# A change to a kernel

A Trainium2 kernel in Tile. Each change is traced through the code before it is run; then its result is given, and at the end why.

## The inputs

From the reference program:

~~~python
kernel_name = 'mk_conv_seq_d2_conv_nchw384_70bf76'
~~~

The reference program's inputs, by name, type and shape:

~~~text
x: float32 [8, 384, 32, 32]
L0_conv_w_qkv: float32 [1152, 384]
L0_conv_b_qkv: float32 [1152]
L0_conv_w_proj: float32 [384, 384]
L0_conv_b_proj: float32 [384]
L0_conv_g1: float32 [384]
L0_conv_beta1: float32 [384]
L0_conv_g2: float32 [384]
L0_conv_beta2: float32 [384]
L0_conv_w_fc1: float32 [1536, 384]
L0_conv_b_fc1: float32 [1536]
L0_conv_w_fc2: float32 [384, 1536]
L0_conv_b_fc2: float32 [384]
L1_conv_dw_w: float32 [384, 1, 7, 7]
L1_conv_dw_b: float32 [384]
L1_conv_ln_w: float32 [384]
L1_conv_ln_b: float32 [384]
L1_conv_w1: float32 [384, 1536]
L1_conv_b1: float32 [1536]
L1_conv_grn_gamma: float32 [1536]
L1_conv_grn_beta: float32 [1536]
L1_conv_w2: float32 [1536, 384]
L1_conv_b2: float32 [384]
~~~

## The kernel

This version passes the check below. Parts that the changes do not touch are left out, as marked.

~~~python
import heapq
from contextlib import ExitStack
import concourse.bass as bass
import concourse.tile as tile
from concourse import mybir
from concourse._compat import with_exitstack
from concourse.masks import make_identity
F32 = mybir.dt.float32
AF = mybir.ActivationFunctionType
ALU = mybir.AluOpType
AX = mybir.AxisListType
P = 128
B, C, H, W = 8, 384, 32, 32
N = H * W
CT = C // P
HEADS, HD = 8, 48
NP = HEADS // 2
HID = 4 * C
HT = HID // P
KS, PAD = 7, 3
HP, WP = H + 2 * PAD, W + 2 * PAD
NH = N // 2
# ... lines 23 to 75 left out
_WIDTHS = [
    ("bqk", 2 * CT), ("bv", NP), ("bproj", CT), ("g1", CT), ("beta1", CT), ("g2", CT), ("beta2", CT),
    ("bfc1", HT), ("bfc2", CT), ("dww", CT * KS * KS), ("dwb", CT), ("lnw", CT), ("lnb", CT),
    ("b1", HT), ("gamma", HT), ("gbeta", HT), ("b2", CT),
# ... lines 80 to 85 left out
class Flow:
    def __init__(self):
        self.now, self.n, self.due, self.inside = 0.0, 0, [], False
    def pe(self, us):
        self.now += us
        if self.inside:
            return
        self.inside = True
        while self.due and self.due[0][0] <= self.now:
            at, _, chain, paced = heapq.heappop(self.due)
            self._step(chain, at, paced)
        self.inside = False
    def _step(self, chain, at, paced):
        wait = next(chain, None)
# ... lines 100 to 111 left out
        for _ in chain:
# ... lines 113 to 130 left out
):
    nc = tc.nc
    PSUM = bass.MemoryType.PSUM
    const = ctx.enter_context(tc.tile_pool(name="const", bufs=1))
    one = ctx.enter_context(tc.tile_pool(name="one", bufs=1))
    two = ctx.enter_context(tc.tile_pool(name="two", bufs=2))
    three = ctx.enter_context(tc.tile_pool(name="three", bufs=3))
    ring = ctx.enter_context(tc.tile_pool(name="ring", bufs=9))
    small = ctx.enter_context(tc.tile_pool(name="small", bufs=4))
    dram = ctx.enter_context(tc.tile_pool(name="dram", bufs=4, space=bass.MemoryType.DRAM))
    ps_s = ctx.enter_context(tc.tile_pool(name="ps_s", bufs=2, space=PSUM))
    ps_o = ctx.enter_context(tc.tile_pool(name="ps_o", bufs=4, space=PSUM))
    flow = Flow()
# ... lines 144 to 149 left out
    def half(h):
        return slice(h * NH, (h + 1) * NH)
    def image_of(t, b):
        return t[b] if isinstance(b, int) else t[bass.ds(b, 1)].rearrange("o c n -> (o c) n")
    def load_x(b, tag, parts=2, engine=nc.sync):
        xt = one.tile([P, CT, N], F32, tag=tag, bufs=2 if tag == "xn" else 1, name=f"{tag}_{b}")
        src = image_of(x, b).rearrange("(c p) n -> p c n", p=P)
        for i in range(parts):
            cols = slice(i * N // parts, (i + 1) * N // parts)
            engine.dma_start(out=xt[:, :, cols], in_=src[:, :, cols])
        return xt
    vec = const.tile([P, NVEC], F32, name="vec")
    wv_sb = const.tile([P, CT, C], F32, name="wv_sb")
    wproj_sb = const.tile([P, CT, C], F32, name="wproj_sb")
    ones = const.tile([P, P], F32, name="ones")
    eps0 = const.tile([P, 1], F32, name="eps0")
# ... lines 166 to 168 left out
    attn = const.tile([P, NP, NH], F32, name="attn")
# ... lines 170 to 173 left out
    bv = const.tile([P, NP], F32, name="bv")
    bout = const.tile([P, CT], F32, name="bout")
    bfc1 = const.tile([P, HT], F32, name="bfc1_f")
    b1 = const.tile([P, HT], F32, name="b1_f")
    b2 = const.tile([P, CT], F32, name="b2_f")
    def col(name, i):
        at, width = VEC[name]
# ... lines 181 to 185 left out
        return ap.rearrange("p (h w) -> p h w", w=W)
    def o_tile(name):
        return ps_o.tile([P, NH], F32, tag="o", name=name)
    def s_tile(name):
        return ps_s.tile([P, N], F32, tag="s", name=name)
    def weighted(dst, part, name, k):
        if k == 0:
            nc.vector.tensor_scalar(dst, part, col(name, 0), None, ALU.mult)
        else:
            nc.vector.scalar_tensor_tensor(dst, part, col(name, k), dst, ALU.mult, ALU.add)
# ... lines 196 to 201 stand in the diff
    class Weights:
        def __init__(self, plan, held=None):
            self.todo = list(plan)
            self.tiles = {}
            self.held, self.owed = held, 0
            for _ in range(9):
                self.load()
        def release(self):
            self.held = None
            owed, self.owed = self.owed, 0
# ... lines 212 to 233 left out
    def plan_fc2(tag):
        return [((f"fc2_{tag}", a), chunk(wfc2, c)) for c, a in enumerate(RAW)]
    def block_of(w, m, k):
        at = ((m - 1) * HT + 4 * (k - 1)) * P
        return w[:, at : at + 4 * P]
    def plan_thirds(name, w, sums):
        plan = []
        for i, form in enumerate(FORMS):
            plain = form[0] == "a"
            plan.append(((name, i), block_of(w, int(form[1]), int(form[2])) if plain else sums[:, i, :]))
# ... lines 244 to 246 left out
    def plan_singly(name, sums):
        return [((name, g, j), sums[:, g, 5 * j : 5 * j + 5, :]) for g in range(sums.shape[1]) for j in range(3)]
# ... lines 249 to 254 left out
    def plan_w2(tag, fast=True):
        if fast:
            return plan_thirds(f"w2_{tag}", w2, s_w2)
        return [((f"w2_{tag}", a), chunk(w2, c)) for c, a in enumerate(RAW)]
    def linear(lhsT, rhs, nk, name):
        ps = ps_s.tile([P, N], F32, tag="s", name=name)
# ... lines 261 to 271 left out
    def linear_half(lhsT, rhs, nk, h, name, bank=o_tile):
        ps = bank(name)[:, :NH]
# ... lines 274 to 294 left out
    def make_thirds(what, src, us, spare):
        steps, thirds[what] = thirds_of(src, spare)
        for step in steps:
            nc.vector.tensor_tensor(*step)
            yield us
    def tiles_by_thirds(weights, wname, g, rhs, c, banks, behind):
        for slot, n in enumerate(SINGLY):
# ... lines 302 to 329 left out
    def accumulate(bank, pairs):
        for k, (lhsT, rhs) in enumerate(pairs):
            nc.tensor.matmul(out=bank, lhsT=lhsT, rhs=rhs, start=k == 0, stop=k == len(pairs) - 1)
# ... lines 333 to 341 left out
    def token_sums(t, name, fold, wait):
        width = t.shape[-1]
        if fold is None:
            total = o_tile(name)[:, :width]
            nc.tensor.matmul(out=total, lhsT=ones, rhs=t, start=True, stop=True)
            flow.pe(U * width / NH)
            return [(total, slice(0, width))]
        rows = [slice(0, 64), slice(64, P)]
        parts = [(fold, slice(0, width))]
        if fold == "columns":
            parts = [(j, slice(j * width // 2, (j + 1) * width // 2)) for j in range(2)]
        for j, cols in parts:
            nc.gpsimd.dma_start(out=t[rows[j], cols], in_=t[rows[1 - j], cols], accum_op=ALU.add)
        yield wait
        totals = []
        for j, cols in parts:
            total = o_tile(f"{name}_{j}")[:, : cols.stop - cols.start]
            for i in rows:
                nc.tensor.matmul(out=total[i, :], lhsT=ones[rows[j], :64], rhs=t[rows[j], cols], start=True, stop=True)
            flow.pe(U * width / NH / 2)
            totals.append((total, cols))
        return totals
    def layernorm(src, dst, h, eps, g, name, switch, spare=None, spaced=False, slow=1.0, fold=None, wait=3.4, gentle=False, late=0, lag=0, fold_squares=True):
        cols = h if isinstance(h, slice) else half(h)
        if isinstance(h, slice):
            h = h.start
        width = cols.stop - cols.start
# ... lines 369 to 371 left out
        else:
            a = one.tile([P, NH], F32, tag="ln_a", name=f"{name}_a{h}")[:, :width]
        nc.vector.tensor_tensor(a, src[:, 0, cols], src[:, 1, cols], ALU.add)
        if gentle:
            yield 1.2
        nc.vector.tensor_tensor(a, a, src[:, 2, cols], ALU.add)
        yield 2.6 * slow
        totals = yield from token_sums(a, f"{name}_sum{h}", fold, wait)
        yield 0.8
        for ct in range(CT):
            for total, part in totals:
                to, of = dst[:, ct, cols][:, part], src[:, ct, cols][:, part]
                nc.vector.scalar_tensor_tensor(to, total, -1.0 / C, of, ALU.mult, ALU.add)
# ... lines 385 to 387 left out
        if not spare:
            squares = [three.tile([P, NH], F32, tag="ln_sq", name=f"{name}_sq{h}_{ct}")[:, :width] for ct in range(CT)]
        for ct in range(CT):
            nc.scalar.activation(squares[ct], dst[:, ct, cols], AF.Square)
# ... lines 392 to 402 left out
        totals = yield from token_sums(squares[0], f"{name}_var{h}", fold, wait)
        yield 0.8
        if not spare:
            rstd = one.tile([P, NH], F32, tag="ln_rstd", name=f"{name}_rstd{h}")[:, :width]
        if switch:
            ln_table()
        for var, part in totals:
            nc.scalar.activation(rstd[:, part], var, AF.Ln, bias=eps, scale=1.0 / C)
        nc.scalar.activation(rstd, rstd, AF.Exp, scale=-0.5)
        yield (2.6 if switch else 1.2) * slow + late
        for ct in range(CT):
# ... lines 414 to 451 left out
    def qk(b, xn, weights=None):
# ... lines 453 to 456 left out
        def finish(i, m, src, cols=slice(0, N)):
            at = i * CT + m
            bias = bqk[:, at : at + 1]
# ... lines 460 to 513 left out
        ps = o_tile(f"v_{b}_{t}")
# ... lines 515 to 526 left out
    def values(b, xn, tiles=range(KT)):
# ... lines 528 to 530 left out
        for ct in range(CT):
# ... lines 532 to 544 left out
    def average(b, qh, m, outs, sums, backs):
# ... lines 546 to 550 left out
        at = (qh * NP + m) * 8
        part = sums[:, at : at + 8]
        rows = attn[HD : HD + 65 : 64, m, :]
# ... lines 554 to 576 left out
    def attention(b, xt, qT, kT, last_tile, ready, first, next_image):
        sums = two.tile([P, 2 * NP * 8], F32, tag="sums", name=f"sums_{b}")
        outs, chains, ps, backs = {}, {}, {}, ({}, {})
# ... lines 580 to 616 left out
        for n in range(len(steps) + 2):
# ... lines 618 to 627 left out
            if n - 2 == len(steps) // 2 + 6:
# ... lines 629 to 638 left out
                ln = layernorm(xt, xn, 0, eps0, "g2", f"ln2_{b}", False, spaced=True, slow=slow, fold=fold, wait=4.5)
# ... lines 640 to 650 left out
    def exact_attention(xt, qT, kT):
# ... lines 652 to 654 left out
        for qt in range(N // P):
            for m in range(NP):
                for j in range(2):
                    q0 = qt * P
                    head = 2 * m + j
                    rows = slice(64 * j, 64 * j + HD)
# ... lines 661 to 695 left out
    def gelu_half(hid, m, h, xn, weights, wname, name, bank=o_tile):
        w = weights.at(wname, m // CM)[:, m % CM * CT : (m % CM + 1) * CT, :]
        ps = linear_half(lambda k: w[:, k, :], lambda k: xn[:, k, :], CT, h, f"{name}_{h}_{m}", bank)
# ... lines 699 to 705 left out
    def pad_half(xt, r, n):
        rows = slice(n * H // 2, (n + 1) * H // 2)
        nc.scalar.copy(inner(r)[:, rows, :], xt[:, r, half(n)].rearrange("p (h w) -> p h w", w=W))
    def first_to_pad(xt, r, n, bank):
        part, own = (image(t) for t in (bank, xt[:, r, half(n)]))
        rows = slice(n * H // 2, (n + 1) * H // 2)
        nc.vector.scalar_tensor_tensor(inner(r)[:, rows, :], part, col("bfc2", r), own, ALU.add, ALU.add)
    def pad_to_x(xt, r, n):
        rows = slice(n * H // 2, (n + 1) * H // 2)
        nc.scalar.copy(image(xt[:, r, half(n)]), inner(r)[:, rows, :])
        yield 0
    def mlp(b, xt, xn, weights, tag, ln, rest, before_fc2=None, behind_ln=None):
# ... lines 718 to 738 left out
        bias = lambda r: col("bfc2", r)
# ... lines 740 to 743 left out
    def by_thirds(xt, pair, e, made, weights, wname, column, done, name, direct=False, last=False):
# ... lines 745 to 750 left out
        def product(pairs, n=None):
# ... lines 752 to 763 left out
        def temporary(key):
            return two.tile([P, NH], F32, tag="r", name=f"{name}_{key}")
        def bias(r, dst, part):
# ... lines 767 to 875 left out
    def inside(dy, dx, y0, y1):
        rows = slice(max(y0, PAD - dy), min(y1, H + PAD - dy))
        return rows, slice(max(0, PAD - dx), min(W, W + PAD - dx))
    def size(dy, dx, y0, y1):
        rows, cols = inside(dy, dx, y0, y1)
        return 120 + (rows.stop - rows.start) * (cols.stop - cols.start)
    def convolution(acc, us, first=(), y0=0, y1=H, ready=tuple(range(CT)), taken=None, helped=0):
        done = [0] * CT
        ct, n = None, 0
# ... lines 885 to 887 left out
        while min(done) < taps:
# ... lines 889 to 896 left out
            rows, cols = inside(dy, dx, y0, y1)
# ... lines 898 to 907 left out
    def help_convolution(acc, us, taken):
        yield 8.0
        for ct in reversed(range(CT)):
            taken[ct] = float("inf")
            for i in TAPS[KS * KS - HELPED :]:
                dy, dx = divmod(i, KS)
                for h in range(2):
# ... lines 915 to 923 left out
                    nc.gpsimd.dma_start(out=acc[:, ct, half(h)], in_=t, accum_op=ALU.add)
                    yield us
# ... lines 926 to 928 left out
    def grn_up(b, weights, tag):
# ... lines 930 to 932 left out
        def gelu(g, r):
            m = g + 4 * (r - 1)
            other_table(y[:, m, :], y[:, m, :], AF.Gelu, bias=b1[:, m : m + 1])
        def square(g, r):
            m = g + 4 * (r - 1)
            nc.scalar.activation(waste, y[:, m, :], AF.Square, accum_out=gx[:, m : m + 1])
        for g in range(HT // CT):
            tiles = {}
            def bank(name):
                name = "x" if name in "jqm" else name
                if name not in tiles:
                    tiles[name] = o_tile(f"h_{b}_{g}_{name}")
                return tiles[name]
            def behind(n):
# ... lines 947 to 949 left out
                elif g and n == 1:
                    square(g - 1, 2)
                elif g and n == 4:
                    square(g - 1, 1)
                elif n == 14:
                    gelu(g, 3)
                elif n == 7:
                    square(g, 3)
# ... lines 958 to 960 left out
        for what in (gelu, square):
# ... lines 962 to 964 left out
    def grn_up_straight(b, acc, weights, tag):
        y = one.tile([P, HT * N], F32, tag="big", name=f"y_{b}").rearrange("p (m n) -> p m n", m=HT)
        gx = small.tile([P, HT], F32, tag="gx", name=f"gx_{b}")
        for i in range(HT // 2):
            raw = weights.at(f"w1_{tag}", i, "A")
            for m, tiles in ((i, (0, 1, 2)), (i + HT // 2, (5, 3, 4))):
                ps = linear(lambda k: raw[:, tiles[k], :], lambda k: acc[:, k, :], CT, f"h_{b}_{m}")
                other_table(y[:, m, :], ps, AF.Gelu, bias=b1[:, m : m + 1])
# ... lines 973 to 975 left out
    def grn_down_straight(b, y, kept, weights, tag, index, todo):
        rows = [r for r, _ in todo]
        res = []
        def load():
            if len(res) < len(todo):
                r, part = todo[len(res)]
                t = three.tile([P, NH], F32, tag="res", bufs=4, name=f"res_{b}_{r}_{part.start}")[:, : part.stop - part.start]
                nc.sync.dma_start(out=t, in_=kept[r * P : (r + 1) * P, part])
                res.append(t)
        for _ in range(3):
            load()
        for n, (r, part) in enumerate(todo):
            keys = RAW[2 * r : 2 * r + 2]
            tiles = [weights.at(f"w2_{tag}", key)[:, k, :] for key in keys for k in range(HT // 2)]
            ps = o_tile(f"o2_{b}_{r}")[:, : part.stop - part.start]
            for k in range(HT):
                nc.tensor.matmul(out=ps, lhsT=tiles[k], rhs=y(k, part), start=(k == 0), stop=(k == HT - 1))
                flow.pe(U * (part.stop - part.start) / NH)
                if k == 2 and rows.index(r) == n and r + 1 in rows:
                    for key in RAW[2 * r + 2 : 2 * r + 4]:
                        scaled(b, weights.at(f"w2_{tag}", key), key, True)
            if r not in rows[n + 1 :]:
# ... lines 998 to 1000 left out
            nc.sync.dma_start(out=image_of(out, index)[r * P : (r + 1) * P, part], in_=res[n])
            load()
    LAST = [slice(i * W, j * W) for i, j in ((0, 13), (13, 22), (22, 32))]
    CUTS = LAST[0].stop, LAST[0].stop + NH
    PIECES = (
        ((0, slice(0, CUTS[0])),),
        ((1, slice(0, LAST[1].stop - CUTS[0])),),
        ((1, slice(LAST[1].stop - CUTS[0], NH)), (0, slice(CUTS[0], NH))),
    )
    def places(y):
# ... lines 1011 to 1014 left out
        first = [t.rearrange("p (m n) -> p m n", n=NH) for t in first]
# ... lines 1016 to 1022 left out
    def last_up(acc, y, n, gx, weights):
        part, wa = LAST[n], f"w1_{B - 1}_{n}"
        for i in range(HT // 2):
            raw = weights.at(wa, i, "A")
            for m, tiles in ((i, (0, 1, 2)), (i + HT // 2, (5, 3, 4))):
                ps = o_tile(f"h_last_{n}_{m}")[:, : part.stop - part.start]
                for k in range(CT):
                    nc.tensor.matmul(
                        out=ps, lhsT=raw[:, tiles[k], :], rhs=acc[:, k, part], start=(k == 0), stop=(k == CT - 1)
                    )
                    flow.pe(U * (part.stop - part.start) / NH)
                at, pieces = 0, []
                for slot, (which, cols) in enumerate(PIECES[n], n):
                    width = cols.stop - cols.start
                    pieces.append((y(m // 2, which)[:, m % 2, cols], ps[:, at : at + width], slot))
                    at += width
                for dst, src, _ in pieces:
                    other_table(dst, src, AF.Gelu, bias=b1[:, m : m + 1])
# ... lines 1041 to 1043 left out
    def grn_scale(b, gx, weights, tag, y=None, wait=6.5):
        other_table(gx, gx, AF.Sqrt)
        yield wait
        ps = o_tile(f"gxsum_{b}")
        nc.tensor.matmul(out=ps[:, :HT], lhsT=ones, rhs=gx, start=True, stop=True)
# ... lines 1049 to 1051 left out
        nc.vector.tensor_scalar(mean, mean, 1.0 / HID, GRN_EPS, ALU.mult, ALU.add)
        nc.vector.reciprocal(mean, mean)
        scale = small.tile([P, HT], F32, tag="gscale", name=f"gscale_{b}")
        nc.vector.scalar_tensor_tensor(scale, gx, mean, columns("gamma"), ALU.mult, ALU.mult)
        nc.vector.tensor_scalar(scale, scale, 1.0, None, ALU.add)
        row_scale[b] = scale
# ... lines 1058 to 1061 left out
        if b == B - 1:
            for i, n in ((0, 1), (0, 0), (2, 0), (4, 0), (2, 1), (4, 1)):
                for m in range(2 * i, 2 * i + 4):
                    t = y(m // 2, n)[:, m % 2, :]
                    if (i, n) == (0, 0):
                        nc.vector.tensor_scalar(t, t, scale[:, m : m + 1], None, ALU.mult)
                    else:
                        nc.scalar.mul(t, t, scale[:, m : m + 1])
            return
        yield 1.5
        for m in range(HT):
            nc.scalar.mul(y[:, m, :], y[:, m, :], scale[:, m : m + 1])
            yield 1.1
    row_scale = {}
    def scaled(b, w, key, spare=False):
# ... lines 1077 to 1082 left out
        nc.vector.tensor_tensor(w, w, factors, ALU.mult)
        return w
    def grn_down_last(y, kept, weights):
# ... lines 1086 to 1088 left out
        for n, parts in enumerate(parts_last(src)):
            at = n * NH
            for part in parts:
                width = part.shape[-1]
                nc.sync.dma_start(out=xt[:, :, at : at + width], in_=part)
                at += width
        yield
        e = [three.tile([P, 2, NH], F32, tag="p", name=f"w2_e_{b}_{i}") for i in range(2)]
        def done(r, n):
            at = n * NH
            for part in parts_last(image_of(out, b)[r * P : (r + 1) * P, :])[n]:
                width = part.shape[-1]
                nc.sync.dma_start(out=part, in_=xt[:, r, at : at + width])
# ... lines 1102 to 1108 left out
    def grn_down(b, y, xt, weights, tag, index):
        e = [three.tile([P, 2, NH], F32, tag="p", name=f"w2_e_{b}_{i}") for i in range(2)]
# ... lines 1111 to 1116 left out
    def after(first, chain, us=0):
        if us:
            yield us
        while first is not None and first.gi_frame is not None:
            yield 1.0
        yield from chain
    def load_wv():
        nc.scalar.dma_start(out=wv_sb, in_=wv.rearrange("p (c o) -> p c o", c=CT))
    def folds(weights):
        t = two.tile([P, NH], F32, tag="r", name="wv_beta1")[:, :C]
        for k in range(CT):
            weighted(t, wv_sb[:, k, :], "beta1", k)
        u = attn.rearrange("p m n -> p (m n)")
        for m in range(HT):
            w = weights.at("fc1_0", m // CM)[:, m % CM * CT : (m % CM + 1) * CT, :]
# ... lines 1132 to 1137 stand in the diff
            column_sums(ps, m, t[:, head * HD : (head + 1) * HD], slice(64 * j, 64 * j + HD))
        for j in range(2):
            rows = slice(64 * j, 64 * j + HD)
            nc.vector.tensor_tensor(bv[rows, :], ps[rows, :NP], columns("bv")[rows, :], ALU.add)
# ... lines 1142 to 1161 stand in the diff
            if quiet:
                yield 1.0
    def sums_singly(w, store, spare):
        shape = store.shape
        t = spare[:, : shape[1] * shape[2] * P].rearrange("p (g n o) -> p g n o", n=shape[2], o=P)
        nc.gpsimd.dma_start(out=t, in_=w.rearrange("p (g n o) -> p g n o", n=shape[2], o=P))
        yield 9.0
        yield from pause()
        r = {n: t[:, :, i, :] for i, n in enumerate(SINGLY)}
        a12, a13, a21, a22, a23, a31, a32, a33 = (r[n] for n in (12, 13, 9, 4, 14, 0, 3, 10))
        def plus(dst, one_, other, op=ALU.add):
            nc.vector.tensor_tensor(dst, one_, other, op)
        def minus(dst, one_, other):
            nc.vector.scalar_tensor_tensor(dst, one_, -1.0, other, ALU.mult, ALU.subtract)
# ... lines 1176 to 1207 left out
        nc.vector.tensor_scalar(r[12], a12, -1.0, None, ALU.mult)
        nc.vector.tensor_scalar(r[14], r[14], -1.0, None, ALU.mult)
        yield 1.0
        nc.gpsimd.dma_start(out=store, in_=t)
    def prepare(weights, aside):
# ... lines 1213 to 1219 left out
        def load_blocks(w, name, *which):
            t = one.tile([P, CT, N], F32, tag="acc", name=name).rearrange("p c n -> p (c n)")
            parts = []
            for j, (m, k) in enumerate(which):
# ... lines 1224 to 1226 left out
        def spare(name):
            return three.tile([P, NH], F32, tag="res", bufs=4, name=name)
        def forms(name, w, store):
# ... lines 1230 to 1243 left out
            nc.vector.scalar_tensor_tensor(y, a11, -1.0, a33, ALU.mult, ALU.subtract)
# ... lines 1245 to 1252 left out
            nc.vector.tensor_scalar(a12, a12, -1.0, None, ALU.mult)
            keep_form(12, a12)
            nc.vector.tensor_scalar(a23, a23, -1.0, None, ALU.mult)
# ... lines 1256 to 1273 left out
            keep_form(1, a32)
        def shift_through_w1():
            for i in range(0, HT // 2, CT):
                t = one.tile([P, CT, N], F32, tag="xn", bufs=2, name=f"w1_lnb_{i}").rearrange("p c n -> p (c n)")
                t = t[:, : CT * 6 * P]
                nc.gpsimd.dma_start(out=t, in_=w1[:, i * 6 * P : (i + CT) * 6 * P])
                t = t.rearrange("p (i a o) -> p i a o", a=6, o=P)
                yield 22.0
                for r, order in enumerate(((0, 1, 2), (5, 3, 4))):
                    dst = t[:, :, order[0], :]
# ... lines 1284 to 1299 stand in the diff
                for s in range(2):
                    nc.gpsimd.dma_start(out=t[:, s], in_=chunk(w2, 2 * r + s).rearrange("p (k o) -> p k o", o=P))
                yield 14.0
                h = HT // 2
                for s in range(2):
                    yield from pause()
                    g = columns("gbeta")[:, s * h : (s + 1) * h].unsqueeze(2).to_broadcast((P, h, P))
                    nc.vector.tensor_tensor(t[:, s], t[:, s], g, ALU.mult)
                    yield 1.0
                yield from pause()
# ... lines 1310 to 1315 left out
                ps = ps_s.tile([P, N], F32, tag="s", name=f"b2_{r}")
                column_sums(ps, 0, t[:, 0, 0, :])
                nc.scalar.activation(b2[:, r : r + 1], ps[:, :1], AF.Identity, bias=col("b2", r), scale=1.0)
# ... lines 1319 to 1331 left out
    def first_values(xn):
# ... lines 1333 to 1335 left out
        sums, values_of = {}, {}
        def cols(i):
            return slice(i * n, (i + 1) * n)
        def total(kind, i, k, parts):
            if (kind, i) not in sums:
                pool, tag = (ps_o, "o") if kind == "sum" else (ps_s, "s")
                sums[kind, i] = pool.tile([P, 2 * n], F32, tag=tag, name=f"ln1_0_{kind}{i}")
            for j in parts if k is None else [k]:
                rhs = xn[:, j, cols(i)] if kind == "sum" else held[i][:, j, :]
                nc.tensor.matmul(
                    out=sums[kind, i][:, :n], lhsT=ones, rhs=rhs, start=(j == parts[0]), stop=(j == parts[-1])
                )
        def step(what):
# ... lines 1349 to 1351 left out
            if op == "A":
                first, second = ((xn[:, 0, cols(i)], xn[:, 1, cols(i)]), (a, xn[:, 2, cols(i)]))[k]
# ... lines 1354 to 1356 left out
            elif op == "S":
                dst = xn[:, k, cols(i)]
                nc.vector.scalar_tensor_tensor(dst, sums["sum", i][:, :n], -1.0 / C, dst, ALU.mult, ALU.add)
            elif op == "Q":
                nc.scalar.activation(t[:, k, :], xn[:, k, cols(i)], AF.Square)
            elif op == "L":
                nc.scalar.activation(a, sums["var", i][:, :n], AF.Ln, bias=eps0, scale=1.0 / C)
            elif op == "E":
                nc.scalar.activation(a, a, AF.Exp, scale=-0.5)
            elif op == "M":
                dst = xn[:, k, cols(i)]
                nc.vector.scalar_tensor_tensor(dst, dst, col("g1", k), a, ALU.mult, ALU.mult)
# ... lines 1369 to 1372 left out
        for what in FIRST.split():
            if what.startswith("sum"):
                i = int(what[3])
                added = f"A{i}0" in FIRST
                if added:
                    sums["sum", i] = ps_o.tile([P, 2 * n], F32, tag="o", name=f"ln1_0_sum{i}")
                    nc.tensor.matmul(out=sums["sum", i][:, :n], lhsT=ones, rhs=held[i][:, 3, :], start=True, stop=True)
                else:
                    total("sum", i, None, (0, 1, 2))
            elif what.startswith("var"):
                i = int(what[3])
                total("var", i, int(what[4]) if what[4:] else None, (0, 1, 2) if what[4:] else (0,))
            else:
                step(what)
    def whether_fine():
# ... lines 1388 to 1390 left out
        nc.vector.tensor_tensor(fine[:, 0:1], fine[:, 0:1], fine[:, 1:2], ALU.mult)
        return fine
    def whether_again(fine):
        ps = o_tile("n_fine")
        nc.tensor.matmul(out=ps[:, :1], lhsT=ones, rhs=fine[:, 0:1], start=True, stop=True)
# ... lines 1396 to 1399 left out
    def main():
        nc.gpsimd.memset(ones, 1.0)
        nc.gpsimd.memset(eps0, EPS0)
# ... lines 1403 to 1409 left out
        nc.sync.dma_start(out=wproj_sb, in_=wproj.rearrange("p (c o) -> p c o", c=CT))
        ln_table()
        warm = o_tile("warm")
        for _ in range(9):
            nc.tensor.matmul(out=warm[:, :P], lhsT=ones, rhs=ones, start=True, stop=True)
        first_values(xn)
        nc.gpsimd.memset(bv, 0.0)
# ... lines 1417 to 1435 left out
        weights = Weights(plan, "fc2_0")
        t = three.tile([P, 2, NH], F32, tag="p", name="wqk_beta1").rearrange("p a n -> p (a n)")[:, : 2 * C]
        for k in range(CT):
            weighted(t, wqk_in(large[0])[:, k, :, :].rearrange("p m o -> p (m o)"), "beta1", k)
        ps = o_tile("bqk")
        for i in range(2 * CT):
            column_sums(ps, i, t[:, i * P : (i + 1) * P])
        nc.vector.tensor_tensor(bqk, ps[:, : 2 * CT], columns("bqk"), ALU.add)
        nc.vector.tensor_scalar(bqk[:, :CT], bqk[:, :CT], SCALE, None, ALU.mult)
        state = {"help": None, "xn": xn, "conv": None, "acc": None, "norm1": None, "norm3": None}
        kept = {}
        def start_conv(b, us, *first):
            acc = state["acc"] = one.tile([P, CT, N], F32, tag="acc", name=f"acc_{b}")
            taken = {}
            state["conv"] = flow.spawn(convolution(acc, us, first, taken=taken, helped=HELPED), paced=True)
            state["help"] = flow.spawn(help_convolution(acc, 2.7, taken), paced=True)
        def conv_norm(b, ln):
            if b == 0:
                xn = state["xn"]
                norm = abreast(xn, xn, eps0, "g1", "ln1_1", True, gentle=True, fold=False, slow=1.3)
# ... lines 1456 to 1472 left out
                yield from sums_singly(w[:, g * width : (g + 1) * width], store[:, g : g + 1], spare)
                yield 8.0
        def end_convolution(b):
            if b > 0:
                flow.finish(state["help"])
                flow.finish(state["conv"])
        def end_soon(b):
            end_convolution(b)
            yield 16.0 if b > 1 else 22.0
        def norm_of_next(b, us):
# ... lines 1483 to 1511 stand in the diff
            for h, a, square in pairs:
                nc.vector.tensor_tensor(square, square, a, ALU.add)
                nc.scalar.activation(a, xn[:, 2, half(h)], AF.Square)
                yield 1.5
# ... lines 1516 to 1529 stand in the diff
                    nc.vector.scalar_tensor_tensor(part, part, col("g1", ct), a, ALU.mult, ALU.mult)
                    yield 1.2
        def before_fc2(b):
            end_convolution(b)
            spare = state["spare"] = one.tile([P, CT, N], F32, tag="xn", bufs=2, name=f"thirds_{b}")
            if b > 0:
                state["w1"] = flow.spawn(after(state["norm3"], make_thirds("w1", state["acc"], 1.4, spare)))
        def next_values(b):
            if b < B:
                flow.finish(state["norm1"])
# ... lines 1540 to 1542 left out
        def last_norm(part, slow):
            return layernorm(last[0], last[0], part, eps1, "lnw", f"ln3_{B - 1}", True, slow=slow)
        ready = [], []
        def last_convolution(h, ct, ln=None):
# ... lines 1547 to 1552 left out
            if ct == 0:
                rows = (LAST[0].stop // W, H) if h else (0, LAST[0].stop // W)
                conv = convolution(last[0], 0.76 if h else 0.66, (), *rows, ready[h])
# ... lines 1556 to 1558 left out
        for b in range(B):
# ... lines 1560 to 1589 left out
            if b < B - 1:
# ... lines 1591 to 1593 left out
                scale = flow.spawn(grn_scale(b - 1, gx, weights, b - 1, y))
                next_values(b + 1)
                flow.finish(scale)
# ... lines 1597 to 1600 left out
            else:
# ... lines 1602 to 1604 left out
                scale = flow.spawn(grn_scale(b - 1, gx, weights, b - 1))
                flow.finish(state["norm_a"])
                sums = small.tile([P, CT + 1, HT], F32, tag="gx_last", bufs=1, name="gx_last")
                y_last = places(y)
                last_up(last[0], y_last, 0, sums, weights)
                flow.finish(scale)
                halves = lambda k, part: y[:, k, part]
# ... lines 1612 to 1616 left out
        last_up(last[0], y_last, 1, sums, weights)
# ... lines 1618 to 1620 left out
        gx = sums[:, 0, :]
        nc.vector.tensor_tensor(gx, gx, sums[:, 1, :], ALU.add)
        down = grn_down_last(y_last, kept[B - 1], weights)
        next(down)
        last_up(last[0], y_last, 2, sums, weights)
        for i in range(2, CT + 1):
            nc.vector.tensor_tensor(gx, gx, sums[:, i, :], ALU.add)
        scale = flow.spawn(grn_scale(B - 1, gx, weights, B - 1, y_last, 4.5))
        grn_down_straight(*args, f"{B - 2}_b", B - 2, blocks[-1:])
        flow.finish(scale)
# ... lines 1631 to 1636 left out
    def exact_path():
        exact[0] = True
        load_wv()
        with tc.For_i(0, B) as b:
# ... lines 1641 to 1644 left out
            flow.finish(both(xn, xn, eps0, "g1", "ln1_x", True))
# ... lines 1646 to 1650 left out
            flow.finish(layernorm(xt, xn, 0, eps0, "g2", "ln2_x", True))
            ln = layernorm(xt, xn, 1, eps0, "g2", "ln2_x", True)
# ... lines 1653 to 1665 left out
def _vectors(i):
# ... lines 1667 to 1670 left out
    def pairs(a):
# ... lines 1672 to 1676 left out
    parts = {
        "bqk": np.concatenate([tiles(bqkv[:C][DENSE]), tiles(bqkv[C : 2 * C][DENSE])], 1),
        "bv": pairs(bqkv[2 * C :]),
# ... lines 1680 to 1684 left out
        "bfc1": tiles(i["L0_conv_b_fc1"]),
# ... lines 1686 to 1690 left out
        "b1": tiles(i["L1_conv_b1"]),
# ... lines 1692 to 1696 left out
def _arrays(i):
    import numpy as np
    def rows(a):
        a = np.asarray(a)
        return a.reshape(-1, P, a.shape[1]).transpose(1, 0, 2).reshape(P, -1)
    def columns(a):
        a = np.asarray(a)
        return a.reshape(-1, P, a.shape[1] // P, P).transpose(1, 2, 0, 3).reshape(P, -1)
# ... lines 1705 to 1715 left out
    qk = np.concatenate([wqkv[:C][DENSE].T, wqkv[C : 2 * C][DENSE].T], 1)
    return {
        "x": np.asarray(i["x"]).reshape(B, C, N),
        "vecs": _vectors(i),
        "wqk": rows(qk),
        "wqkt": in_thirds(qk, [[CT - 1 - r, 2 * CT - 1 - r] for r in range(CT)]),
        "wv": rows(wqkv[2 * C :].T),
        "wproj": rows(np.asarray(i["L0_conv_w_proj"])[:, DENSE].T),
        "wfc1": columns(np.asarray(i["L0_conv_w_fc1"]).T),
        "wfc2": columns(np.asarray(i["L0_conv_w_fc2"]).T),
        "w1": in_pairs(i["L1_conv_w1"]),
        "w1t": in_thirds(i["L1_conv_w1"], [[4 * r + g for g in range(4)] for r in range(CT)]),
        "w2": columns(i["L1_conv_w2"]),
    }
def kernel(**inputs):
# ... lines 1731 to 1735 left out
    for name, a in _arrays(inputs).items():
        a = np.ascontiguousarray(a)
        arrays[f"in_{name}"] = a
        args.append(nc.dram_tensor(f"in_{name}", a.shape, mybir.dt.from_np(a.dtype), kind="ExternalInput").ap())
    args.append(nc.dram_tensor("out_y", (B, C, N), F32, kind="ExternalOutput").ap())
# ... lines 1741 to 1744 left out
~~~

## The check

Each version is built for the chip and then run in the instruction-level simulator with its race detector on. The run must end, and the outputs must be finite and agree with the reference within bounds. A version can fail by a data race, a semaphore race, a deadlock, NaN or inf, wrong values, a read of memory that it has not written, or a refusal by the build. The simulator fills memory that was never written with NaN and refuses most reads of bytes that still belong to an earlier tile. Tile gives a tile its slot at its first write; tiles of one tag take their slots in the order in which the code first writes them, while other ready work may be reordered; a deadlock over slots is found when the kernel is built.

## Change 1, to the kernel above

~~~diff
--- before.py
+++ after.py
@@ -196,6 +196,15 @@
     def column_sums(ps, i, weights, rows=slice(0, P)):
         nc.tensor.matmul(out=ps[rows, i : i + 1], lhsT=weights, rhs=ones[:, 0:1], start=True, stop=True)
         flow.pe(0.2)
+    ROWS = slice(0, 64), slice(64, P)
+    def two_sums(name, weights, n=HT // 2):
+        ps = [o_tile(f"{name}_{r}") for r in range(2)]
+        for k in range(n):
+            for r, rows in enumerate(ROWS):
+                w = weights(r * n + k)
+                nc.tensor.matmul(out=ps[r][:, k : k + 1], lhsT=w[rows, :], rhs=ones[rows, 0:1], start=True, stop=True)
+            flow.pe(0.2)
+        return ps
     def columns(name):
         at, width = VEC[name]
         return vec[:, at : at + width]
@@ -1132,6 +1141,9 @@
             for k in range(CT):
                 weighted(u[:, m * P : (m + 1) * P], w[:, k, :], "beta2", k)
             yield 1.0
+        for r, rows in enumerate(ROWS):
+            cols = slice(r * HT // 2 * P, (r + 1) * HT // 2 * P)
+            nc.gpsimd.dma_start(out=u[rows, cols], in_=u[ROWS[1 - r], cols], accum_op=ALU.add)
         ps = o_tile("bv_f")
         for head in range(HEADS):
             j, m = head % 2, head // 2
@@ -1142,20 +1154,18 @@
         for own, other in pieces(lambda m: bv[:, m : m + 1]):
             nc.sync.dma_start(out=other, in_=own)
         yield 3.0
-        ps = o_tile("bfc1")
-        for m in range(HT):
-            column_sums(ps, m, u[:, m * P : (m + 1) * P])
-        nc.vector.tensor_tensor(bfc1, ps[:, :HT], columns("bfc1"), ALU.add)
+        t = two.tile([P, NH], F32, tag="r", name="wproj_bv")[:, :C]
+        nc.vector.tensor_scalar(t, wproj_sb[:, 0, :], bv[:, 0:1], None, ALU.mult)
+        for m in range(1, CT):
+            nc.vector.scalar_tensor_tensor(t, wproj_sb[:, m, :], bv[:, m : m + 1], t, ALU.mult, ALU.add)
+        ps = two_sums("bfc1", lambda m: u[:, m * P : (m + 1) * P])
+        for r in range(2):
+            at = slice(r * HT // 2, (r + 1) * HT // 2)
+            nc.vector.tensor_tensor(bfc1[:, at], ps[r][:, : HT // 2], columns("bfc1")[:, at], ALU.add)
+        yield 3.0
         ps = o_tile("bout")
         for ct in range(CT):
-            for m in range(CT):
-                nc.tensor.matmul(
-                    out=ps[:, ct : ct + 1],
-                    lhsT=wproj_sb[:, m, ct * P : (ct + 1) * P],
-                    rhs=bv[:, m : m + 1],
-                    start=(m == 0),
-                    stop=(m == CT - 1),
-                )
+            column_sums(ps, ct, t[:, ct * P : (ct + 1) * P])
         nc.vector.tensor_tensor(bout, ps[:, :CT], columns("bproj"), ALU.add)
     def pause():
         for _ in range(24):
@@ -1284,16 +1294,15 @@
                     nc.vector.tensor_scalar(dst, dst, col("lnb", 0), None, ALU.mult)
                     for k in (1, 2):
                         nc.vector.scalar_tensor_tensor(dst, t[:, :, order[k], :], col("lnb", k), dst, ALU.mult, ALU.add)
-                yield 5.0
-                ps = ps_s.tile([P, N], F32, tag="s", name=f"b1_{i}")
                 for r, a in enumerate((0, 5)):
-                    for k in range(CT):
-                        column_sums(ps, r * CT + k, t[:, k, a, :])
+                    nc.gpsimd.dma_start(out=t[ROWS[r], :, a, :], in_=t[ROWS[1 - r], :, a, :], accum_op=ALU.add)
+                yield 8.0
+                ps = two_sums(f"b1_{i}", lambda m: t[:, m % CT, 5 * (m // CT), :], CT)
                 for r in range(2):
                     for k in range(CT):
                         m = i + r * HT // 2 + k
                         bias = dict(bias=col("b1", m), scale=1.0)
-                        nc.scalar.activation(b1[:, m : m + 1], ps[:, r * CT + k : r * CT + k + 1], AF.Identity, **bias)
+                        nc.scalar.activation(b1[:, m : m + 1], ps[r][:, k : k + 1], AF.Identity, **bias)
         def shift_through_w2():
             for r in range(CT):
                 t = blocks(f"w2_gbeta_{r}")
@@ -1483,29 +1492,41 @@
             xn, name = state["xn"], f"ln1_{b + 1}"
             places = [three.tile([P, NH], F32, tag="res", bufs=4, name=f"{name}_{i}") for i in range(4)]
             pairs = [(h, places[2 * h], places[2 * h + 1]) for h in range(2)]
-            rows = [slice(0, 64), slice(64, P)]
+            quarters = [slice(j * NH // 2, (j + 1) * NH // 2) for j in range(2)]
             def fold(t, h):
-                nc.gpsimd.dma_start(out=t[rows[h], :], in_=t[rows[1 - h], :], accum_op=ALU.add)
-            def total(t, h, kind):
-                if kind == "sum":
-                    ps = s_tile(f"{name}_sum{h}")[:, :NH]
-                else:
-                    ps = o_tile(f"{name}_var{h}")
-                nc.tensor.matmul(out=ps, lhsT=ones[rows[h], :], rhs=t[rows[h], :], start=True, stop=True)
+                nc.gpsimd.dma_start(out=t[ROWS[h], :], in_=t[ROWS[1 - h], :], accum_op=ALU.add)
+            def strip(h, j):
+                return slice(64 * h + 32 * j, 64 * h + 32 * j + 32)
+            def fold_again(t, h):
+                for j, q in enumerate(quarters):
+                    nc.gpsimd.dma_start(out=t[strip(h, j), q], in_=t[strip(h, 1 - j), q], accum_op=ALU.add)
+            def totals(kind, of):
+                both_banks = s_tile(f"{name}_{kind}0").rearrange("p (j n) -> p j n", j=2)[:, :, : NH // 2]
+                single = [o_tile(f"{name}_{kind}1_{j}")[:, : NH // 2] for j in range(2)]
+                for h in range(2):
+                    for j, q in enumerate(quarters):
+                        out = single[j] if h else both_banks[:, j, :]
+                        rows = strip(h, j)
+                        nc.tensor.matmul(out=out, lhsT=ones[rows, :], rhs=of[h][rows, q], start=True, stop=True)
                 flow.pe(U / 2)
-                return ps
+                whole = lambda t: t.rearrange("p (j n) -> p j n", j=2)
+                return [[(both_banks, whole)], [(single[j], lambda t, q=q: t[:, q]) for j, q in enumerate(quarters)]]
             for h, a, _ in pairs:
                 nc.vector.tensor_tensor(a, xn[:, 0, half(h)], xn[:, 1, half(h)], ALU.add)
             for h, a, _ in pairs:
                 nc.vector.tensor_tensor(a, a, xn[:, 2, half(h)], ALU.add)
                 fold(a, h)
-            yield us
-            sums = [total(a, h, "sum") for h, a, _ in pairs]
+            yield 8.0
+            for h, a, _ in pairs:
+                fold_again(a, h)
+            yield us - 8.0
+            sums = totals("sum", [a for _, a, _ in pairs])
             yield 0.8
             for h, a, square in pairs:
                 for ct in range(CT):
                     part = xn[:, ct, half(h)]
-                    nc.vector.scalar_tensor_tensor(part, sums[h], -1.0 / C, part, ALU.mult, ALU.add)
+                    for ps, view in sums[h]:
+                        nc.vector.scalar_tensor_tensor(view(part), ps, -1.0 / C, view(part), ALU.mult, ALU.add)
                     if ct < 2:
                         nc.scalar.activation((square, a)[ct], part, AF.Square)
                 yield 3.0
@@ -1516,14 +1537,18 @@
             for h, a, square in pairs:
                 nc.vector.tensor_tensor(square, square, a, ALU.add)
                 fold(square, h)
+            yield 5.0
+            for h, _, square in pairs:
+                fold_again(square, h)
             yield 8.0
-            sums = [total(square, h, "var") for h, _, square in pairs]
+            sums = totals("var", [square for _, _, square in pairs])
             yield 0.8
             ln_table()
             for h, a, _ in pairs:
-                nc.scalar.activation(a, sums[h], AF.Ln, bias=eps0, scale=1.0 / C)
+                for ps, view in sums[h]:
+                    nc.scalar.activation(view(a), ps, AF.Ln, bias=eps0, scale=1.0 / C)
                 nc.scalar.activation(a, a, AF.Exp, scale=-0.5)
-            yield 50.0
+            yield 45.0
             for h, a, _ in pairs:
                 for ct in range(CT):
                     part = xn[:, ct, half(h)]
~~~

### Trace

1. The hunks in order.
- `ROWS` and `two_sums` are new. They take two tiles of tag "o" and issue matmuls with K = 64.
- `folds` gains two accumulating DMAs on `u`, a view of `attn`.
- The end of `folds` computes `bfc1` from two "o" banks, and `bout` from a new tile of tag "r" through `column_sums`, with an added `yield 3.0`.
- `shift_through_w1` gains accumulating DMAs on `t` and swaps its "s" tile for two "o" tiles.
- `norm_of_next` gains a second fold to 32 rows, and `totals` takes one "s" and two "o" tiles per statistic.
- Its readers gain views, and the yields become 8, `us - 8.0`, 5 and 45.

2. Does `two_sums` pair rows with the right columns? With n = 6, r = 0 gives `weights(0..5)` on rows 0:64, and r = 1 gives `weights(6..11)` on rows 64:128. The first trip writes `ps[0][:, 0:1]` and `ps[1][:, 0:1]`, and the last writes column 5 of both. The moving operand `ones[rows, 0:1]` shares the weights' start partition, and the output covers 128 partitions by one column.
Each matmul has `start=True`. The Trainium skill's PSUM page says this clears bits, not data, so columns 0 to 4 survive column 5. The same page warns of two row tiles writing one bank. Here row tile 0 writes only `ps[0]` and row tile 64 only `ps[1]`, and each `o_tile` is 512 fp32, one whole bank. That closes the bank question.

3. Does the fold of `u` feed those rows? `attn` gives 4 * 512 = 2048 columns, of which 12 * 128 = 1536 are used. For r = 0, `cols` is 0:768, and rows 0:64 gain rows 64:128. For r = 1, `cols` is 768:1536, and rows 64:128 gain rows 0:64. Columns 0:768 are exactly m = 0..5.
The two DMAs touch disjoint columns, so neither reads what the other writes. Every `u` block was written by `weighted` for m = 0..11. The accumulation is issued from `nc.gpsimd`, which the accumulate form requires. The matmuls depend on the DMAs through the tile, so completion is awaited. The values of `bfc1[:, at]`, with slices 0:6 and 6:12, then match.

4. Is `bout` still the same number? Before, it was the sum over m and p of `wproj_sb[p, m, o] * bv[p, m]`. Now `t[p, o]` holds the sum over m = 0, 1, 2, and `column_sums` sums over p for each block of 128. `t` is `[:, :C]`, 384 of 512 columns, so ct = 2 ends at 384. `bv` was fully set by memset, the two adds and the `pieces` copies, as the old matmul also needed. The scalars are fp32 [P, 1] operands. The value agrees up to rounding.

5. Can the extra `yield 3.0` let a reader overtake the writer? `u` is read before that yield, so `attn` is freed at the same point of the chain as before. Only `bout` is written later. Its reader in the attention projection and the finish of this chain are in left-out lines. The printed lines show no reader that close.

6. `shift_through_w1`: `t` is [P, 3, 6, 128]. The fold for r = 0 uses a = 0, and for r = 1 uses a = 5. The lambda maps m = 0..2 to `t[:, m, 0, :]` and m = 3..5 to `t[:, m - 3, 5, :]`, which agrees. Both slices were finished by the vector loop, and the partition dim leads in both DMA patterns. `ps[r][:, k : k + 1]` is read for k = 0..2, all of them written.

7. Does `fold_again` combine the right strips? After `fold`, h = 0 holds its totals in rows 0:64. For j = 0, rows 0:32, columns 0:256 gain rows 32:64. For j = 1, rows 32:64, columns 256:512 gain rows 0:32. The column ranges are disjoint. For h = 1 the strips are 64:96 and 96:128, inside `ROWS[1]`, which `fold(a, 1)` filled. The second DMA reads bytes the first accumulates into. Such a chain needs the first's full completion, not queue order, and the tracked overlap in tile `a` supplies that wait.

8. The banks in `totals`: the "s" tile is [P, 1024] fp32, two banks. `rearrange` with j = 2 and a cut to 256 gives columns 0:256 of each bank. Strip 0 writes bank 0, strip 32 bank 1, strip 64 `single[0]` and strip 96 `single[1]`: four row tiles, four banks. Each output is 256 columns, within one bank.
Is a start at partition 96 legal with K = 32? The Trainium skill's TensorE page allows row positions 0/32/64/96 and measures four row tiles at K = 32. Whether the builder derives position 96 unaided is not printed, so some doubt over a refusal stays.

9. The views: `whole(part)` is [P, 2, 256], matching `both_banks`. For h = 1 the lambdas bind `q=q`, and `single[j]` is evaluated in the comprehension, so neither slips to the last j. `scalar_tensor_tensor` has one PSUM input and one SBUF input. Ln writes all 512 columns of `a` in both cases before Exp reads it. The ScalarE squares overwrite `square` and `a` only after the sum matmuls have read `a`, by a tracked dependency. The local `rows` removed from the outer scope is redefined in `totals`, and `fold` uses `ROWS`.

10. Can the new "o" demand deadlock? The pool has 4. `totals` takes two, in order `single[0]`, `single[1]`. If three are held elsewhere, `single[0]` takes the fourth. Its readers, the h = 1, q = 0 updates for ct = 0..2, need no data from `single[1]`. The "s" tile likewise needs no later "s" tile. In `two_sums`, the read of `ps[0]` takes no data from `ps[1]`. If all four are held by a group that is already complete in banks, other matmuls on those banks would have to be scheduled first. No cycle appears in the printed lines, though the spawning lines are left out.

11. `yield us - 8.0` depends on a left-out argument. It moves emission time only, and the data order stays tracked. The total added before the last stage is 5, and 50 becomes 45, so the chain ends when it did.

12. Weighing: the arithmetic, banks and views all agree. The riskiest new access is the matmul on `of[h][rows, q]` at rows 96:128 into `single[1]`. It is closed by `out = single[j] if h else both_banks[:, j, :]`, which gives each row tile its own bank. A refusal over partition 96 comes next in likelihood, then a slot deadlock from the moved tags. The forecast is that the version passes.

Verdict before the run: it passes the check (chance of passing: 69 in 100).

### Result

The version passed the check. It also gave the right result on a Trainium2 chip.

## Why change 1 passed

A near version failed with a data race:

~~~text
PsumBankConflict: PSUM bank conflict (core 0): PE WRITE(ln1_2_sum0_3488) and the earlier PE WRITE(ln1_2_sum0_3488) both use PSUM bank 0, partitions 0-31, and nothing orders them: the earlier instruction is PE instruction #1465 and engine PE is only synchronized with PE instructions through #1453. PSUM collision: two Tensor Engine matmuls from different row tiles (stationary operands at SBUF partitions 0 and 32, tiling mode 32x128) write the same PSUM bank quadrant (partitions 0-127 and 0-127) without ordering. The PE array runs different row tiles of one tiling mode concurrently; on trn2 this is NRT error 1004 (PSUM_COLLISION) at 4 or more fp32 columns per matmul and silently wrong sums at 1 [cut]
~~~

From that version to this one (the hunks that bear on the fault; 5 others are left out):

~~~diff
--- before.py
+++ after.py
@@ -1484,18 +1493,23 @@
             places = [three.tile([P, NH], F32, tag="res", bufs=4, name=f"{name}_{i}") for i in range(4)]
             pairs = [(h, places[2 * h], places[2 * h + 1]) for h in range(2)]
-            rows = [slice(0, 64), slice(64, P)]
+            quarters = [slice(j * NH // 2, (j + 1) * NH // 2) for j in range(2)]
             def fold(t, h):
-                nc.gpsimd.dma_start(out=t[rows[h], :], in_=t[rows[1 - h], :], accum_op=ALU.add)
-            def total(t, h, kind):
-                if kind == "sum":
-                    ps = s_tile(f"{name}_sum{h}")[:, :NH]
-                else:
-                    ps = o_tile(f"{name}_var{h}")
-                for j in range(2):
-                    r = slice(64 * h + 32 * j, 64 * h + 32 * j + 32)
-                    c = slice(256 * j, 256 * j + 256)
-                    nc.tensor.matmul(out=ps[:, c], lhsT=ones[r, :], rhs=t[r, c], start=True, stop=True)
+                nc.gpsimd.dma_start(out=t[ROWS[h], :], in_=t[ROWS[1 - h], :], accum_op=ALU.add)
+            def strip(h, j):
+                return slice(64 * h + 32 * j, 64 * h + 32 * j + 32)
+            def fold_again(t, h):
+                for j, q in enumerate(quarters):
+                    nc.gpsimd.dma_start(out=t[strip(h, j), q], in_=t[strip(h, 1 - j), q], accum_op=ALU.add)
+            def totals(kind, of):
+                both_banks = s_tile(f"{name}_{kind}0").rearrange("p (j n) -> p j n", j=2)[:, :, : NH // 2]
+                single = [o_tile(f"{name}_{kind}1_{j}")[:, : NH // 2] for j in range(2)]
+                for h in range(2):
+                    for j, q in enumerate(quarters):
+                        out = single[j] if h else both_banks[:, j, :]
+                        rows = strip(h, j)
+                        nc.tensor.matmul(out=out, lhsT=ones[rows, :], rhs=of[h][rows, q], start=True, stop=True)
                 flow.pe(U / 2)
-                return ps
+                whole = lambda t: t.rearrange("p (j n) -> p j n", j=2)
+                return [[(both_banks, whole)], [(single[j], lambda t, q=q: t[:, q]) for j, q in enumerate(quarters)]]
             for h, a, _ in pairs:
                 nc.vector.tensor_tensor(a, xn[:, 0, half(h)], xn[:, 1, half(h)], ALU.add)
@@ -1503,11 +1517,15 @@
                 nc.vector.tensor_tensor(a, a, xn[:, 2, half(h)], ALU.add)
                 fold(a, h)
-            yield us
-            sums = [total(a, h, "sum") for h, a, _ in pairs]
+            yield 8.0
+            for h, a, _ in pairs:
+                fold_again(a, h)
+            yield us - 8.0
+            sums = totals("sum", [a for _, a, _ in pairs])
             yield 0.8
             for h, a, square in pairs:
                 for ct in range(CT):
                     part = xn[:, ct, half(h)]
-                    nc.vector.scalar_tensor_tensor(part, sums[h], -1.0 / C, part, ALU.mult, ALU.add)
+                    for ps, view in sums[h]:
+                        nc.vector.scalar_tensor_tensor(view(part), ps, -1.0 / C, view(part), ALU.mult, ALU.add)
                     if ct < 2:
                         nc.scalar.activation((square, a)[ct], part, AF.Square)
~~~

The easiest place to break was the set of K = 32 matmuls in `totals`. `strip(0, 0)` and `strip(0, 1)` start at partitions 0 and 32, so they are different row tiles, which the PE array may run concurrently.

What keeps them apart is `s_tile(...).rearrange("p (j n) -> p j n", j=2)[:, :, : NH // 2]` together with `out = single[j] if h else both_banks[:, j, :]`. The "s" tile is 1024 fp32, two 2 KiB banks, so j = 0 and j = 1 use one each. Strips 64 and 96 go to two separate "o" tiles.

The near version instead cut one tile to `[:, :NH]`, 512 fp32, which is one bank. It then wrote `ps[:, c]` with c = 0:256 and 256:512 from rows 0:32 and 32:64. The message names exactly this for `ln1_2_sum0`: PSUM bank 0, operands at SBUF partitions 0 and 32, tiling mode 32x128. Disjoint columns do not help.

The rule stands in the message and in the Trainium skill's PSUM page: row tiles of one mode must not share a bank × quadrant unordered.

The near version also lacked `fold_again`, so each matmul would have summed 32 rows of a 64-row total; that effect was not run.

The trace in hindsight. The forecast was right. Step 8 decided it: four row tiles, four banks, which is exactly what the near version's message turns on; step 2 applied the same test to `two_sums`. Step 7 closes the second need, the fold to 32 rows.

Step 5 rests on unseen readers of `bout`. Step 10 rests partly on left-out spawning lines, and its clause on all four slots being held is a guess.

The result settles the doubt in step 8 about a start at partition 96: it was built and was right on a chip. It also settles step 10's slot deadlock, which the build would have found, and step 5's order for this program.

To carry over. When a matmul is split along K into row tiles issued with nothing ordering them, map each row tile's output to its physical PSUM bank: two row tiles of one mode in one bank × quadrant collide even on disjoint columns. Where the row tiles' outputs are not added afterwards, check too that the rows each tile reads already hold the whole sum.
